# A change to a kernel

A Trainium2 kernel in raw Bass. Each change is traced through the code before it is run; then its result is given, and at the end why.

## The inputs

The reference program's inputs, by name, type and shape:

~~~text
x: float32 [100000, 128]
src: int32 [25000]
dst: int32 [25000]
edge_attr_50: float32 [25000, 50]
edge_weight: float32 [25000]
L0_gnn_W_n2m: float32 [128, 64]
L0_gnn_W_edge: float32 [50, 64]
L0_gnn_W_q: float32 [64, 64]
L0_gnn_b_q: float32 [64]
L0_gnn_W_k: float32 [64, 64]
L0_gnn_b_k: float32 [64]
L0_gnn_W_v: float32 [64, 64]
L0_gnn_b_v: float32 [64]
L0_gnn_W_e: float32 [64, 64]
L0_gnn_W_skip: float32 [64, 64]
L0_gnn_b_skip: float32 [64]
L0_gnn_W_beta: float32 [192, 1]
L0_gnn_W_m2n: float32 [64, 128]
L1_gnn_w1: float32 [128, 128]
L1_gnn_w2: float32 [128, 128]
L1_gnn_b: float32 [128]
~~~

## The kernel

This version passes the check below. Parts that the changes do not touch are left out, as marked.

~~~python
from contextlib import ExitStack
import concourse.bass as bass
from concourse import mybir
F32 = mybir.dt.float32
BF16 = mybir.dt.bfloat16
I32 = mybir.dt.int32
ALU = mybir.AluOpType
ACT = mybir.ActivationFunctionType
AX_X = mybir.AxisListType.X
P = 128
D = 128
DM = 64
R = 50
H = 4
C = DM // H
NJ = 4
GN = NJ * P
U = 4
EPS = 1e-5
TOP = 88.0
FAR = 1e38
LEAD = 60.0
NZ = 3
NP = 1
QSCALE = 1.0 / C ** 0.5
def wait(eng, sem, value):
    if not (isinstance(value, int) and value <= 0):
        eng.wait_ge(sem, value)
def live(k, lag, n):
    return not isinstance(k, int) or 0 <= k - lag < n
def back(k, u, it, lag):
    return k - lag, (u - lag) % U, it + (u - lag) // U
def uses(n, slot):
    return -(-(n - slot) // U)
def run_steps(eng, n, lag, step):
    first, whole = max(1, -(-lag // U)), (n - 1) // U
    for k in range(first * U):
        step(k, k % U, k // U)
    with eng.Fori(first, whole) as it:
        for u in range(U):
            step(it * U + u, u, it)
    for k in range(whole * U, n + lag):
        step(k, k % U, k // U)
def all_steps(n, lag, step):
    for k in range(n + lag):
        step(k, k % U, k // U)
def gnn_kernel(nc, x, xT, src, dst, ea, eaT, ew, w_n2mT, w_edgeT, w_q, b_q, w_k, b_k, w_v, b_v,
               w_e, w_skip, b_skip, w_beta, w_m2n, w_1, w_2, b_1, out):
    N = x.shape[0]
    E = src.shape[1]
    T = -(-E // (P * U)) * U
    EP = P * T
    G = -(-N // (GN * U)) * U
    assert G == T and G * GN - N < GN and EP - E < T
    VLAST = T - (EP - E)
    T2 = T // 2
    T4 = T // NJ
    G1 = T2 // 2
    GC = G1 + 8
    E1 = 8
    UV = 12
    TC = T // 4
    SCANS = H + H * C
    h_tab = nc.dram_tensor("h_tab", (N, D), F32, kind="Internal").ap()
    h_two = nc.dram_tensor("h_two", (GC * GN, D), F32, kind="Internal").ap()
    hd_scr = nc.dram_tensor("hd_scr", (T2, P, 2 * D), F32, kind="Internal").ap()
    dst_tab = nc.dram_tensor("dst_s", (EP + 2, 1), I32, kind="Internal").ap()
    ea_s = nc.dram_tensor("ea_s", (EP, R), F32, kind="Internal").ap()
    ea_t = ea_s.rearrange("(p t) r -> p t r", p=P)
    eaT_s = nc.dram_tensor("eaT_s", (T2, R, 2 * P), F32, kind="Internal").ap()
    src_tab = nc.dram_tensor("src_s", (E, 1), I32, kind="Internal").ap()
    ew_tab = nc.dram_tensor("ew_s", (E, 1), F32, kind="Internal").ap()
    dst_s, src_s, ew_s = (tab.rearrange("n a -> a n") for tab in (dst_tab, src_tab, ew_tab))
    with ExitStack() as ctx:
        def sb(name, shape, dt=F32):
            return ctx.enter_context(nc.sbuf_tensor(name, shape, dt))
        def sem(name):
            return ctx.enter_context(nc.semaphore(name))
        pt = ctx.enter_context(nc.psum_tensor("pt", [P, 2, 512], F32))
        pk = ctx.enter_context(nc.psum_tensor("pk", [P, 2, 512], F32))
        pd = ctx.enter_context(nc.psum_tensor("pd", [P, 2, NJ, 256], F32))
        pd_bank = pd[:, :, :, :].rearrange("p s (b j) n -> p s b (j n)", b=2)
# ... lines 83 to 86 left out
        val = sb("val", [P, H, C, T])
        alpha = sb("alpha", [P, H, T])
        scan_buf = sb("scan_buf", [P, H * (4 * T + 1)])
        def scan_part(first, n):
            return scan_buf[:, H * first:H * (first + n)].rearrange("p (h t) -> p h t", h=H)
        cexp = scan_part(0, T)
# ... lines 93 to 95 left out
        psame = pfar
        ew_t = sb("ew_t", [P, T])
        gidx = sb("gidx", [P, T, 2], I32)
        sidx = sb("sidx", [P, T], I32)
        ring_a = sb("ring_a", [P, U, D])
        ring_b = sb("ring_b", [P, U, D])
        pair = sb("pair", [P, 2, 2 * D])
        carg = pair[:, 0, 0:D]
        ea_in = sb("ea_in", [P, 1, R])
        q_sb = sb("q_sb", [P, 2, DM])
        prod = sb("prod", [P, 2, DM])
        own = sb("own", [P, 5 * D])
        o3 = own[:, 2 * D:4 * D].rearrange("p (i n) -> p i n", i=2)
        xg = sb("xg", [P, U, GN])
        hd_own = own[:, 0:2 * D]
        oT = [ring_b[:, 0, :], ring_b[:, 1, :], own[:, 4 * D:5 * D]]
        mloc = [own[:, 0:2 * (T + 1)].rearrange("p (h t) -> p h t", h=2), sb("mloc_b", [P, 2, T + 1])[:, :, :]]
        decay = own[:, 2 * (T + 1):2 * (T + 1) + H * TC].rearrange("p (h t) -> p h t", h=H)
        hd2 = [ring_a[:, 0:2, :].rearrange("p a f -> p (a f)"), ring_a[:, 2:4, :].rearrange("p a f -> p (a f)"),
               ring_b[:, 2:4, :].rearrange("p a f -> p (a f)"), hd_own]
        stats_b = sb("stats_b", [P, U, 2, 3])
        lv_b = sb("lv_b", [P, U, 2])
        rs_b = sb("rs_b", [P, U, 2])
        nb_b = sb("nb_b", [P, U, 2])
        xgT = scan_buf[:, 0:U * GN].rearrange("p (u n) -> p u n", u=U)
        hpre = sb("hpre", [P, U, GN])
        hpre_b = scan_buf[:, 2 * GN:4 * GN].rearrange("p (u n) -> p u n", u=U)
        hout_own = sb("hout", [P, 2, GN])
# ... lines 124 to 126 left out
        em = sb("em", [P, 2, NJ])
        ep = sb("ep", [P, 2, NJ])
# ... lines 129 to 133 left out
        def rs_of(ju, i):
            return rs[:, ju, i // 2, i % 2:i % 2 + 1]
        def nb_of(ju, i):
            return nb[:, ju, i // 2, i % 2:i % 2 + 1]
        def mean_of(ju, i):
            return stats[:, ju, i // 2, i % 2, 1:2]
        ident = sb("ident", [P, P])
# ... lines 141 to 144 left out
        r_o = sb("r_o", [P, 2, D + 1])
# ... lines 146 to 173 left out
        CH = EP // 8
# ... lines 175 to 186 left out
        keepT = hpre[:, 0, 2 * D:3 * D]
        cumT = hpre[:, 1, 0:P + 1]
        carm = sb("carm", [P, 2 * H])
        fade = sb("fade", [P, 2 * H])
        carn = sb("carn", [P, DM + H])
        S = {n: sem(n) for n in (
            "w_in", "fill_e", "pad_in", "ea_cp", "ea_cp2", "z_cp", "edge_in", "padded", "id0", "id1", "fills", "wprod", "wcopy",
            "rows", "r_o", "rows_in", "dsteps", "issued", "drops", "drop_in", "checked", "ordered",
            "g_all", "g_iota", "g_rank", "ranked", "g_one", "g_ea", "g_out", "g_back", "g_turn",
            "t_a", "xsT_a", "kv_a", "q_a", "v_a", "pr_a", "al_a",
            "mm_d1", "cl_d1", "em_d1", "ep_d1", "be_d1", "pre_d1", "bn_d1", "lv_d1", "rs_d1", "nb_d1", "na_d1",
            "piece_a", "log_a", "sc", "sc_pe", "sc_act",
            "os_b1", "t_b1", "oT_b1", "mm_b1", "cl_b1", "em_b1", "xb_b1", "ep_b1", "be_b1", "pre_b1", "bn_b1",
            "lv_b1", "rs_b1", "h_b1", "na_b1",
            "h_cp", "agg_b2", "run_b2", "t_d2", "hT_d2", "mm_d2", "u_d2", "bn_d2", "lv_d2", "rs_d2", "out_d2", "na_d2",
            "cy_c", "t_c", "tc_c", "mm_c", "u_c", "bn_c", "lv_c", "rs_c", "z_c")}
        ring = {n: [sem(f"{n}{u}") for u in range(U)] for n in (
            "xs_in", "xd_in", "xg_in", "xgT_in", "h_st",
            "hd_st", "h_sc", "hg_in", "z_st", "hd_in", "z_sc")}
        last = T // U * 16
        ring["ea_in"] = [sem(f"ea_in{i}") for i in range(2)]
        UG = U + 2
        GL = U
        hs_in = [sem(f"hs_in{i}") for i in range(UG)]
        n0 = N - GN
        def node0(g):
            return n0 if isinstance(g, int) and g == G - 1 else g * GN
        def rows_of(tab, g):
            b = node0(g)
            if isinstance(b, int):
                return tab[b:b + GN, :].rearrange("(p j) f -> p (j f)", j=NJ)
            return tab[bass.ds(b, GN), :].rearrange("(p j) f -> p (j f)", j=NJ)
        def store_group(eng, tab, st, j, ju):
            if isinstance(j, int) and j == G - 1:
                for q in range(U):
                    eng.wait_ge(ring[st][q], last - (16 if q == ju else 0))
            eng.dma_start(rows_of(tab, j), hout[ju]).then_inc(ring[st][ju], 16)
        val_row = val[:, :, :, :].rearrange("p h c t -> p (h c t)")
        hv_in = [sem(f"hv_in{i}") for i in range(UV)]
        def h_rows(g):
            if g < G1:
                return xg[:, g % U, :]
            i = (g - G1) % UV
            return val_row[:, i * GN:(i + 1) * GN]
        def h_sem(g):
            return ring["hg_in"][g % U] if g < G1 else hv_in[(g - G1) % UV]
        def h_uses(g):
            return 16 * (g // U + 1) if g < G1 else 16 * ((g - G1) // UV + 1)
        def bank_of(g):
            return (g - G1 + 1) % 2 if g >= G1 else 0
        block = ctx.enter_context(nc.Block())
        @block.sync
        def _(sp):
            sp.wait_ge(S["padded"], 1)
            sp.dma_start(dst_s[0:1, 0:1], pad_i[0:1, P - 1:P]).then_inc(S["pad_in"], 16)
            sp.dma_start(dst_s[0:1, 1:E + 1], dst).then_inc(S["pad_in"], 16)
            sp.dma_start(dst_s[0:1, E + 1:EP + 2], pad_i[0:1, 0:EP + 1 - E]).then_inc(S["pad_in"], 16)
            sp.wait_ge(S["fill_e"], 1)
            sp.dma_start(s_int[0:P - 1, :], src[0:1, 0:(P - 1) * T].rearrange("a (p t) -> (a p) t", t=T))\
                .then_inc(S["edge_in"], 16)
            sp.dma_start(s_int[P - 1:P, 0:VLAST], src[0:1, (P - 1) * T:E]).then_inc(S["edge_in"], 16)
            sp.wait_ge(S["pad_in"], 3 * 16)
            for i, shift in enumerate((1, 0, 2)):
# ... lines 250 to 257 left out
            for i in range(3):
                sp.dma_start(bias3[i:i + 1, :], brow_b[0:1, i, :]).then_inc(S["rows_in"], 16)
            sp.wait_ge(S["r_o"], 1)
            sp.dma_start(r_o[DM:P, 1, :], r_o[0:DM, 0, :]).then_inc(S["rows_in"], 16)
            sp.wait_ge(S["ea_cp"], 16)
            sp.wait_ge(S["ordered"], 1)
            def step_a(k, u, it):
                j = k - 2
                if j >= 0 and j % 2 == 0:
                    if j == 2 * E1:
                        sp.wait_ge(S["ea_cp2"], 16)
                    wait(sp, S["kv_a"], j - 2)
                    sp.dma_start(pair[0:R, j // 2 % 2, :], eaT_s[j // 2, :, :]).then_inc(ring["ea_in"][j // 2 % 2], 16)
                if live(k, 0, T):
                    wait(sp, S["pre_d1"], k - U + 1)
                    sp.dma_start(xg[:, u, :], rows_of(x, k)).then_inc(ring["xg_in"][u], 16)
                    wait(sp, S["mm_d1"], k - U + 1)
                    sp.dma_start(xgT[:, u, :], xT[k, :, :]).then_inc(ring["xgT_in"][u], 16)
            all_steps(T, 2, step_a)
            for q in range(U):
                sp.wait_ge(ring["h_st"][q], last)
            def load_h(g):
                if U <= g < G1:
                    sp.wait_ge(S["u_d2"], g - U + 1)
                elif g >= G1 + UV:
                    sp.wait_ge(S["u_d2"], g - UV + 1)
                if g == G1:
                    sp.wait_ge(S["os_b1"], T2)
                if g == GC:
                    for q in range(U):
                        sp.wait_ge(ring["h_sc"][q], 32 * uses(T2, q))
                sp.dma_start(h_rows(g), rows_of(h_two if g < GC else h_tab, g)).then_inc(h_sem(g), 16)
            for g in range(GC):
                sp.dma_start(rows_of(h_two, g), rows_of(h_tab, g)).then_inc(S["h_cp"], 16)
            sp.wait_ge(S["h_cp"], 16 * GC)
            sp.wait_ge(S["mm_d1"], G)
            sp.wait_ge(S["pre_d1"], G)
            for g in range(U):
                load_h(g)
            for s in range(T2 + 5):
# ... lines 298 to 306 left out
            for q in range(U):
                sp.wait_ge(ring["hd_st"][q], 16 * uses(T2, q))
            for q in range(T4):
                u = q % U
# ... lines 311 to 319 left out
        def _(gp):
            gp.memset(ident[:, :], 0.0).then_inc(S["id0"], 1)
            gp.wait_ge(S["id0"], 1)
            gp.affine_select(out=ident[:, :], in_=ident[:, :], compare_op=ALU.not_equal, fill=1.0, base=0,
# ... lines 324 to 326 left out
            with gp.If(unsorted > 0):
                gp.wait_ge(S["z_cp"], 16)
                gp.wait_ge(S["ea_cp"], 16)
                gp.wait_ge(S["ea_cp2"], 16)
                gp.dma_start(dst_all.bitcast(I32), dst_s[0:1, 1:EP + 1].to_broadcast([P, EP])).then_inc(S["g_all"], 16)
                gp.iota(jrow.bitcast(I32), [[1, CH]], base=0, channel_multiplier=0).then_inc(S["g_iota"], 1)
                gp.iota(eidx.bitcast(I32), [[1, T]], base=0, channel_multiplier=T).then_inc(S["g_iota"], 1)
# ... lines 334 to 337 left out
                def send(t, last_row, seen):
# ... lines 339 to 348 left out
                    gp.wait_ge(S["g_one"], 1 + 5 * (t + 1))
                    gp.wait_ge(S["g_ea"], seen + (32 if last_row else 16))
                    gp.sem_inc(S["issued"], 1)
                    for tab, one, i, top in ((src_tab[:, :], one_src.bitcast(I32), 0, top_edge),
# ... lines 353 to 372 left out
                with gp.Fori(0, T2) as q:
                    for i in range(2):
# ... lines 375 to 377 left out
                        gp.dma_start(eaT_s[bass.ds(q, 1), :, i * P:(i + 1) * P].rearrange("a r p -> p (a r)"),
                                     ea_in[:, 0, :], allow_slow_non_contiguous=True).then_inc(S["g_turn"], 16)
                        gp.wait_ge(S["g_turn"], q * 64 + (32 * i + 32))
                gp.wait_ge(S["g_back"], 7 * 16)
            gp.sem_inc(S["ordered"], 1)
            gp.wait_ge(S["dsteps"], 1)
            top_row = gp.to_reg(N - 1)
            for k in range(T):
                u = k % U
                if k >= U:
                    gp.wait_ge(S["t_a"], k - U + 1)
                gp.indirect_dma_start(out=ring_a[:, u, :], out_offset=None, in_=x[:, :],
                                      in_offset=bass.IndirectOffsetOnAxis(ap=gidx[:, k, 0:1], axis=0))\
                    .then_inc(ring["xs_in"][u], 16)
                gp.indirect_dma_start(out=ring_b[:, u, :], out_offset=None, in_=x[:, :],
                                      in_offset=bass.IndirectOffsetOnAxis(ap=gidx[:, k, 1:2], axis=0))\
                    .then_inc(ring["xd_in"][u], 16)
            for q in range(U):
                gp.wait_ge(ring["h_st"][q], last)
            gp.wait_ge(S["h_cp"], 16 * GC)
            for k in range(T2):
                u = k % U
                gp.wait_ge(S["h_b1"], k + 1)
                gp.wait_ge(S["na_b1"], k + 1)
                for i in range(2):
                    gp.indirect_dma_start(out=h_tab[:, :],
                                          out_offset=bass.IndirectOffsetOnAxis(ap=sidx[:, 2 * k + i:2 * k + i + 1], axis=0),
                                          in_=hd2[u][:, i * D:(i + 1) * D], in_offset=None, bounds_check=top_row,
                                          oob_is_err=False).then_inc(ring["h_sc"][u], 16)
            for q in range(U):
                gp.wait_ge(ring["h_sc"][q], 32 * uses(T2, q))
            gp.wait_ge(S["t_a"], T)
            gp.wait_ge(S["mm_b1"], T2)
            for q in range(U):
                gp.wait_ge(ring["hd_st"][q], 16 * uses(T2, q))
            for k in range(T + GL):
                if k < T:
# ... lines 415 to 420 left out
                if j >= 0:
                    gp.wait_ge(hs_in[j % UG], 16 * (j // UG + 1))
                    gp.tensor_tensor(agg[:, j, :], agg[:, j, :], ew_t[:, j:j + 1].to_broadcast([P, D]),
                                     ALU.mult).then_inc(S["agg_b2"], 1)
            for q in range(U):
                gp.wait_ge(ring["z_st"][q], last)
            for k in range(T):
# ... lines 428 to 430 left out
                gp.indirect_dma_start(out=out[:, :],
                                      out_offset=bass.IndirectOffsetOnAxis(ap=sidx[:, k:k + 1], axis=0),
                                      in_=hout[q % U][:, i * D:(i + 1) * D], in_offset=None, bounds_check=top_row,
                                      oob_is_err=False).then_inc(ring["z_sc"][q % U], 16)
        @block.tensor
        def _(pe):
            pe.wait_ge(S["w_in"], 16 * 16)
            pe.matmul(pk[:, 0, 0:3 * DM], n2mT, kvq_w, start=True, stop=True).then_inc(S["wprod"], 1)
            pe.matmul(pk[0:R, 1, 0:DM], edgeT, e_w, start=True, stop=True).then_inc(S["wprod"], 1)
            pe.matmul(pt[0:DM, 0, 0:P], skip_w, n2mT, start=True, stop=True).then_inc(S["wprod"], 1)
            pe.wait_ge(S["wcopy"], 2)
            pe.matmul(pt[:, 1, 0:D + 1], wnsT, r_c[:, :], start=True, stop=True).then_inc(S["wprod"], 1)
            pe.matmul(pd[0:1, 0, 0, 0:D + 1], bskip, r_c[:, :], start=True, stop=True).then_inc(S["wprod"], 1)
            pe.wait_ge(S["wcopy"], 5)
            pe.wait_ge(S["rows_in"], 4 * 16)
            pe.wait_ge(S["id1"], 1)
            for k in range(T + 2):
# ... lines 448 to 459 left out
                if k < T:
# ... lines 461 to 467 left out
                    pe.transpose(pt[:, u % 2, 0:P], ring_b[:, u, :], ident[:, :])
                    pe.transpose(pt[:, u % 2, P:2 * P], ring_a[:, u, :], ident[:, :]).then_inc(S["t_a"], 1)
                    pe.wait_ge(ring["xgT_in"][u], 16 * (k // U + 1))
                    if k > 1:
                        pe.wait_ge(S["pre_d1"], k - 1)
                    for b in range(2):
                        pe.matmul(pd[:, u % 2, 2 * b:2 * b + 2, 0:D + 1], ones3[:, :], bias_x2,
                                  start=True, stop=False)
                        for j in (2 * b, 2 * b + 1):
                            mm = pe.matmul(pd[:, u % 2, j, 0:D + 1], xgT[:, u, j * P:(j + 1) * P], w_sx[:, 0:D + 1],
                                           start=False, stop=j % 2 == 1)
                    mm.then_inc(S["mm_d1"], 1)
            pe.wait_ge(S["sc"], 1)
            pe.transpose(pt[0:H, 0, 0:P], sum_a[:, 0:H], ident[:, :])
            pe.transpose(pt[0:H, 0, P:2 * P], sum_b[:, 0:H], ident[:, :]).then_inc(S["sc_pe"], 1)
            pe.wait_ge(S["sc"], 2)
            pe.transpose(pt[:, 1, 0:H], cumT[0:H, 0:P], ident[0:H, 0:H])
            pe.transpose(pt[:, 1, H:2 * H], cumT[0:H, 1:P + 1], ident[0:H, 0:H]).then_inc(S["sc_pe"], 1)
            pe.wait_ge(S["sc"], 4)
            pe.transpose(pt[0:DM + H, 0, 0:P], sum_a[:, 0:DM + H], ident[:, :])
            pe.transpose(pt[0:DM + H, 0, P:2 * P], sum_b[:, 0:DM + H], ident[:, :]).then_inc(S["sc_pe"], 1)
            pe.wait_ge(S["sc"], 5)
            pe.transpose(pt[:, 1, 0:DM + H], cumT[0:DM + H, 0:P], ident[0:DM + H, 0:DM + H]).then_inc(S["sc_pe"], 1)
            pe.wait_ge(S["sc"], 6)
            def b1_turn(k):
                pe.wait_ge(S["os_b1"], k + 1)
                if k > 0:
                    pe.wait_ge(S["oT_b1"], k)
                pe.transpose(pt[:, 1, 0:P], o3[:, k % 2, :], ident[:, :]).then_inc(S["t_b1"], 1)
            def b1_product(j):
                pe.wait_ge(S["oT_b1"], j + 1)
                if j > 1:
                    pe.wait_ge(S["pre_b1"], j - 1)
                for i in range(2):
                    o = pd_bank[:, j % 2, i, 0:2 * D + 1]
                    pe.matmul(o, ones3[:, :], bias3[:, 0:2 * D + 1], start=True, stop=False)
                    pe.matmul(o, xdT_all[:, 2 * j + i, :], w_sx[:, :], start=False, stop=False)
                    mm = pe.matmul(pd_bank[:, j % 2, i, 0:D + 1], oT[j % 3], r_o[:, i, :], start=False, stop=True)
                mm.then_inc(S["mm_b1"], 1)
            def d2_turn(g):
                pe.wait_ge(h_sem(g), h_uses(g))
                if g == G1:
                    pe.wait_ge(S["oT_b1"], T2)
                elif 0 < g <= G1 + 1:
                    pe.wait_ge(S["hT_d2"], g if g < G1 else g - 1)
                elif g > 0:
                    pe.wait_ge(S["hT_d2"], g - 1)
                for i in range(NJ):
                    mm = pe.transpose(pt[:, bank_of(g), i * P:(i + 1) * P], h_rows(g)[:, i * D:(i + 1) * D], ident[:, :])
                mm.then_inc(S["t_d2"], 1)
            def d2_product(g):
                pe.wait_ge(S["hT_d2"], g + 1)
                if g > 1:
                    pe.wait_ge(S["u_d2"], g - 1)
                pe.matmul(pk[:, g % 2, :].rearrange("p (j f) -> p j f", j=NJ), ones3[:, :], bias_z4,
                          start=True, stop=False)
                for i in range(NJ):
                    mm = pe.matmul(pk[:, g % 2, i * D:(i + 1) * D], xgT[:, g % 2, i * P:(i + 1) * P],
                                   w1_sb[:, :], start=False, stop=i == NJ - 1)
                mm.then_inc(S["mm_d2"], 1)
            b1_turn(0)
            b1_turn(1)
            for s in range(T2):
                b1_product(s)
                if s + 2 < T2:
                    b1_turn(s + 2)
                if s % 2 == 0:
                    d2_turn(s // 2)
                    if s > 0:
                        d2_product(s // 2 - 1)
            for g in range(G1, G + 1):
                if g < G:
                    d2_turn(g)
                d2_product(g - 1)
            def carry_turns():
                pe.wait_ge(S["sc"], 7)
                pe.transpose(pt[:, 0, 0:P], sum_a, ident[:, :])
                pe.transpose(pt[:, 0, P:2 * P], sum_b, ident[:, :]).then_inc(S["sc_pe"], 1)
            def carry_product():
                pe.wait_ge(S["sc"], 8)
                pe.matmul(pt[:, 1, 0:D], cumT[:, 0:P], w2_sb[:, :], start=True, stop=True).then_inc(S["sc_pe"], 1)
            for k in range(T4 + 1):
                if k < T4:
                    u = k % 2
                    pe.wait_ge(ring["hd_in"][k % U], 16 * (k // U + 1))
                    if k > 1:
                        pe.wait_ge(S["tc_c"], k - 1)
                    for i in range(NJ):
                        pe.transpose(pd_bank[:, u, 0, i * P:(i + 1) * P], xg[:, k % U, i * D:(i + 1) * D], ident[:, :])
                    pe.wait_ge(S["run_b2"], NJ * k + NJ - 1)
                    for i in range(NJ):
                        mm = pe.transpose(pd_bank[:, u, 1, i * P:(i + 1) * P], agg[:, NJ * k + i, :], ident[:, :])
                    mm.then_inc(S["t_c"], 1)
                if k == 2:
                    carry_product()
                if k > 0:
# ... lines 564 to 571 left out
                    for i in range(NJ):
                        o = pk[:, j % 2, i * D:(i + 1) * D]
                        pe.matmul(o, xgT[:, j % 2, i * P:(i + 1) * P], w1_sb[:, :], start=False, stop=False)
                        mm = pe.matmul(o, xgT[:, 2 + j % 2, i * P:(i + 1) * P], w2_sb[:, :], start=False,
                                       stop=i == NJ - 1)
                    mm.then_inc(S["mm_c"], 1)
                if k == 1:
                    carry_turns()
        def inv_std(act, spread, per, log_v, r, mv_sem, lv_sem, rs_sem, j):
            wait(act, mv_sem, j + 1)
            act.activation(log_v, spread, ACT.Ln, bias=eps_c[:, 0:1], scale=per).then_inc(lv_sem, 1)
            wait(act, lv_sem, j + 1)
            act.activation(r, log_v, ACT.Exp, scale=-0.5).then_inc(rs_sem, 1)
        def exp_minus(act, e, logit, sign, cl_sem, em_sem, j):
            act.activation(e, logit, ACT.Relu, bias=top_c[:, 0:1], scale=sign).then_inc(cl_sem, 1)
            wait(act, cl_sem, j + 1)
            act.activation(e, e, ACT.Exp, bias=top_c[:, 0:1], scale=-1.0).then_inc(em_sem, 1)
        eps_c = sb("eps_c", [P, 1])
        top_c = sb("top_c", [P, 1])
        @block.scalar
        def _(act):
# ... lines 593 to 618 left out
            def scale_rows(ju, n, first=0):
                for i in range(first, n):
                    ins = act.activation(hout[ju][:, i * D:(i + 1) * D], hpre[:, ju, i * D:(i + 1) * D],
                                         ACT.Identity, bias=nb_of(ju, i), scale=rs_of(ju, i))
                return ins
            act.wait_ge(S["z_cp"], 16)
            def chunk_exps(c):
                cols = slice(c * TC, (c + 1) * TC)
                act.wait_ge(S["log_a"], c + 1)
                act.activation(decay, decay, ACT.Exp)
                act.activation(alpha[:, :, cols], alpha[:, :, cols], ACT.Exp).then_inc(S["sc_act"], 1)
            def step_a(k, u, it):
                c = k // TC - 1
                if 0 <= c < 3 and k % TC == 2 + 5:
                    chunk_exps(c)
                if live(k, 2, T):
# ... lines 635 to 638 left out
                    vo = val[:, :, :, j] if isinstance(j, int) else \
                        val[:, :, :, bass.ds(j, 1)].rearrange("p h c a -> p h (c a)")
                    act.activation(vo, kv, ACT.Copy).then_inc(S["v_a"], 1)
                    act.activation(q_sb[:, ju % 2, :], pk[:, ju % 2, 2 * DM:3 * DM], ACT.Copy).then_inc(S["q_a"], 1)
                if live(k, 0, T):
                    wait(act, S["t_a"], k + 1)
                    wait(act, S["kv_a"], k - 1)
                    act.activation(xT_two[:, k:k + 3:2, :], pt[:, u % 2, 0:2 * P].rearrange("p (a n) -> p a n", a=2),
                                   ACT.Copy).then_inc(S["xsT_a"], 1)
                    wait(act, S["mm_d1"], k + 1)
                    wait(act, S["pre_d1"], k - 1)
# ... lines 650 to 662 left out
                if live(k, 1, T):
                    wait(act, S["lv_d1"], j + 1)
                    act.activation(rs[:, ju, :, :], lv[:, ju, :, :], ACT.Exp, scale=-0.5).then_inc(S["rs_d1"], 1)
                if live(k, 4, T):
                    g, gu, _ = back(k, u, it, 4)
                    wait(act, S["na_d1"], g + 1)
                    store_group(act, h_tab, "h_st", g, gu)
            all_steps(T, 4, step_a)
            chunk_exps(3)
            act.wait_ge(S["sc"], 3)
            act.activation(fade[:, :], fade[:, :], ACT.Exp)
            act.activation(cexp[:, :, :], cexp[:, :, :], ACT.Exp).then_inc(S["sc_act"], 1)
            def b1_evict(k):
                act.wait_ge(S["t_b1"], k + 1)
                if k > 2:
                    act.wait_ge(S["mm_b1"], k - 2)
                act.activation(oT[k % 3], pt[:, 1, 0:P], ACT.Copy).then_inc(S["oT_b1"], 1)
            def b1_gate(j):
                act.wait_ge(S["mm_b1"], j + 1)
                if j > 1:
                    act.wait_ge(S["pre_b1"], j - 1)
                exp_minus(act, em[:, j % 2, 0:2], pd_bank[:, j % 2, :, D], 1.0, S["cl_b1"], S["em_b1"], j)
                act.activation(pair[:, j % 2, :].rearrange("p (i f) -> p i f", i=2),
                               pd_bank[:, j % 2, :, D + 1:2 * D + 1], ACT.Copy).then_inc(S["xb_b1"], 1)
            def b1_rows(j):
                ju = j % U
                act.wait_ge(S["h_b1"], j + 1)
                if j >= U:
                    act.wait_ge(ring["h_sc"][ju], 32 * (j // U))
                    act.wait_ge(ring["hd_st"][ju], 16 * (j // U))
                for i in range(NP):
                    ins = act.activation(hd2[ju][:, i * D:(i + 1) * D], hpre_b[:, ju, i * D:(i + 1) * D],
                                         ACT.Identity, bias=nb_b[:, ju, i:i + 1], scale=rs_b[:, ju, i:i + 1])
                ins.then_inc(S["na_b1"], 1)
            def d2_evict(g):
                act.wait_ge(S["t_d2"], g + 1)
                if g > 1:
                    act.wait_ge(S["mm_d2"], g - 1)
                act.activation(xgT[:, g % 2, :], pt[:, bank_of(g), :], ACT.Copy).then_inc(S["hT_d2"], 1)
            def d2_rows(g):
                act.wait_ge(S["out_d2"], g + 1)
                if g >= U:
                    act.wait_ge(ring["z_st"][g % U], 16 * (g // U))
                scale_rows(g % U, NZ).then_inc(S["na_d2"], 1)
            def d2_store(g):
                act.wait_ge(S["na_d2"], g + 1)
                store_group(act, out, "z_st", g, g % U)
            def d2_spread(g):
                inv_std(act, stats[:, g % U, :, :, 2], 1.0 / D, lv[:, g % U, :, :], rs[:, g % U, :, :],
                        S["bn_d2"], S["lv_d2"], S["rs_d2"], g)
            act.wait_ge(S["sc"], 6)
            b1_evict(0)
            b1_evict(1)
            for s in range(T2 + 3):
                if s < T2:
                    b1_gate(s)
                if s + 2 < T2:
                    b1_evict(s + 2)
                if 0 <= s - 3:
                    b1_rows(s - 3)
                if 0 <= s - 1 < T2:
                    j = s - 1
                    inv_std(act, stats_b[:, j % U, :, 2], 1.0 / D, lv_b[:, j % U, :], rs_b[:, j % U, :],
# ... lines 726 to 735 left out
            def c_evict(k):
                u = k % 2
                act.wait_ge(S["t_c"], k + 1)
                if k > 1:
                    act.wait_ge(S["mm_c"], k - 1)
                else:
                    act.wait_ge(S["mm_d2"], G - 1 + k)
                act.activation(xgT[:, u, :], pd_bank[:, u, 0, :], ACT.Copy)
                act.activation(xgT[:, 2 + u, :], pd_bank[:, u, 1, :], ACT.Copy).then_inc(S["tc_c"], 1)
            for g in range(G1, G + 5):
                if g < G:
# ... lines 747 to 763 left out
        def _(dve):
            chain = [0]
            s_ch = sem("chain")
            def link(ins):
                chain[0] += 1
                ins.then_inc(s_ch, 1)
                dve.wait_ge(s_ch, chain[0])
# ... lines 771 to 855 left out
            def pair_stats(ju, pairs):
                for i in range(pairs):
                    two = hpre[:, ju, 2 * i * D:2 * (i + 1) * D].rearrange("p (j f) -> p f j", j=2)
                    ins = dve.bn_stats(stats[:, ju, i, :, :].rearrange("p j s -> p (j s)"), two)
                return ins
            def neg_mean(ju, pairs):
                return dve.scalar_tensor_tensor(out=nb[:, ju, 0:pairs, :], in0=stats[:, ju, 0:pairs, :, 1],
                                                scalar=-1.0, in1=rs[:, ju, 0:pairs, :], op0=ALU.mult, op1=ALU.mult)
            def normalise(to, pieces, ju, n, first=0):
                for i in range(first, n):
                    ins = dve.tensor_scalar(to(i), pieces(i), mean_of(ju, i), rs_of(ju, i),
                                            ALU.subtract, ALU.mult)
                return ins
            pieces = [0]
            def piece_done(ins):
                pieces[0] += 1
                ins.then_inc(S["piece_a"], 1)
            def last_piece():
                wait(dve, S["piece_a"], pieces[0])
            def local_max(c, h):
                m = mloc[h // 2]
                return dve.tensor_tensor_scan(m[:, h % 2, 1 + c * TC:1 + (c + 1) * TC], far[:, c * TC:(c + 1) * TC],
                                              alpha[:, h, c * TC:(c + 1) * TC],
                                              m[:, h % 2, c * TC:c * TC + 1] if c else -FAR, ALU.add, ALU.max)
            def below_max(c, two):
                a, b = c * TC, (c + 1) * TC
                al = alpha[:, 2 * two:2 * two + 2, a:b]
                dve.tensor_tensor(al, al, mloc[two][:, :, a + 1:b + 1], ALU.subtract)
                return dve.tensor_tensor(decay[:, 2 * two:2 * two + 2, :], mloc[two][:, :, a:b],
                                         mloc[two][:, :, a + 1:b + 1], ALU.subtract)
            def cut_runs(c):
                return dve.tensor_tensor(decay, decay, far[:, c * TC:(c + 1) * TC].rearrange("p (a t) -> p a t", a=1)
                                         .to_broadcast([P, H, TC]), ALU.add)
            def weigh(c, i, n):
                h, q = i // n, i % n
                w = C // n
                vh = val[:, h, q * w:(q + 1) * w, c * TC:(c + 1) * TC]
                return dve.tensor_tensor(vh, vh, alpha[:, h, c * TC:(c + 1) * TC].rearrange("p (a t) -> p a t", a=1)
                                         .to_broadcast([P, w, TC]), ALU.mult)
            def run_scan(c, i):
                a, b = c * TC, (c + 1) * TC
                h = i if i < H else (i - H) // C
                row = alpha[:, h, :] if i < H else val[:, h, (i - H) % C, :]
                return dve.tensor_tensor_scan(row[:, a:b], decay[:, h, :], row[:, a:b],
                                              row[:, a - 1:a] if c else 0.0, ALU.mult, ALU.add)
# ... lines 901 to 967 left out
            for i in range(2):
                dve.tensor_copy(sum_a[:, 2 * i:2 * i + 2], mloc[i][:, :, T])
            dve.tensor_copy(sum_b[:, 0:H], pfar[:, T - 1:T].to_broadcast([P, H])).then_inc(S["sc"], 1)
            below_max(3, 0)
            link(below_max(3, 1))
# ... lines 973 to 976 left out
            dve.tensor_tensor_scan(cumT[0:H, 1:P + 1], keepT[0:H, :], pt[0:H, 0, 0:P], -FAR, ALU.add, ALU.max)\
                .then_inc(S["sc"], 1)
            dve.wait_ge(S["v_a"], T)
            dve.wait_ge(S["sc_act"], 4)
# ... lines 981 to 994 left out
            dve.tensor_tensor(cexp[:, :, :], pfar[:, :].rearrange("p (a t) -> p a t", a=1).to_broadcast([P, H, T]),
                              cexp[:, :, :], ALU.subtract).then_inc(S["sc"], 1)
            for i in range(SCANS):
                ins = run_scan(3, i)
# ... lines 999 to 1004 left out
            dve.tensor_copy(sum_b[:, 0:DM].rearrange("p (h c) -> p h c", h=H), keep4.to_broadcast([P, H, C]))
            dve.tensor_copy(sum_b[:, DM:DM + H], fade[:, H:2 * H]).then_inc(S["sc"], 1)
            dve.memset(cumT[0:DM + H, 0:1], 0.0)
            dve.wait_ge(S["sc_pe"], 3)
            link(dve.tensor_copy(keepT[0:DM + H, :], pt[0:DM + H, 0, P:2 * P]))
            dve.tensor_tensor_scan(cumT[0:DM + H, 1:P + 1], keepT[0:DM + H, :], pt[0:DM + H, 0, 0:P], 0.0,
                                   ALU.mult, ALU.add).then_inc(S["sc"], 1)
            for q in range(U):
                dve.wait_ge(ring["h_st"][q], last)
            dve.wait_ge(S["sc_pe"], 4)
            link(dve.tensor_copy(carn[:, :], pt[:, 1, 0:DM + H]))
            for h in range(H):
                ins = dve.scalar_tensor_tensor(out=alpha[:, h, :], in0=cexp[:, h, :], scalar=carn[:, DM + h:DM + h + 1],
                                               in1=alpha[:, h, :], op0=ALU.mult, op1=ALU.add)
            link(ins)
            dve.reciprocal(alpha[:, :, :], alpha[:, :, :])
            for h in range(H):
                for c in range(C):
                    ins = dve.scalar_tensor_tensor(out=val[:, h, c, :], in0=cexp[:, h, :],
                                                   scalar=carn[:, h * C + c:h * C + c + 1], in1=val[:, h, c, :],
                                                   op0=ALU.mult, op1=ALU.add)
            ins.then_inc(S["sc"], 1)
            dve.wait_ge(S["sc"], 6)
            dve.tensor_tensor_scan(psame[:, :], same[:, :], same[:, :], 1.0, ALU.min, ALU.min)
            def b1_gather_o(k):
                if k > 1:
                    dve.wait_ge(S["t_b1"], k - 1)
                dve.tensor_tensor(o3[:, k % 2, :].rearrange("p (i h c) -> p h c i", i=2, h=H),
                                  val[:, :, :, 2 * k:2 * k + 2],
                                  alpha[:, :, 2 * k:2 * k + 2].rearrange("p h (a i) -> p h a i", a=1)
                                  .to_broadcast([P, H, C, 2]), ALU.mult).then_inc(S["os_b1"], 1)
            def b1_mix(j):
                ju = j % U
                dve.wait_ge(S["em_b1"], j + 1)
                dve.tensor_scalar(ep[:, j % 2, 0:2], em[:, j % 2, 0:2], 1.0, None, ALU.add).then_inc(S["ep_b1"], 1)
                dve.wait_ge(S["ep_b1"], j + 1)
                dve.reciprocal(beta[:, j % 2, 0:2], ep[:, j % 2, 0:2]).then_inc(S["be_b1"], 1)
                dve.wait_ge(S["xb_b1"], j + 1)
                if j >= U:
                    dve.wait_ge(S["h_b1"], j - U + 1)
                    dve.wait_ge(S["na_b1"], j - U + 1)
                dve.wait_ge(S["be_b1"], j + 1)
                for i in range(2):
                    ins = dve.scalar_tensor_tensor(out=hpre_b[:, ju, i * D:(i + 1) * D], in0=pd_bank[:, j % 2, i, 0:D],
                                                   scalar=beta[:, j % 2, i:i + 1],
                                                   in1=pair[:, j % 2, i * D:(i + 1) * D], op0=ALU.mult, op1=ALU.add)
                ins.then_inc(S["pre_b1"], 1)
                dve.wait_ge(S["pre_b1"], j + 1)
                dve.bn_stats(stats_b[:, ju, :, :].rearrange("p j s -> p (j s)"),
                             hpre_b[:, ju, :].rearrange("p (j f) -> p f j", j=2)).then_inc(S["bn_b1"], 1)
            def b1_rows(j):
                ju = j % U
                dve.wait_ge(S["rs_b1"], j + 1)
                dve.scalar_tensor_tensor(out=nb_b[:, ju, :], in0=stats_b[:, ju, :, 1], scalar=-1.0, in1=rs_b[:, ju, :],
                                         op0=ALU.mult, op1=ALU.mult)
                if j >= U:
                    dve.wait_ge(ring["h_sc"][ju], 32 * (j // U))
                    dve.wait_ge(ring["hd_st"][ju], 16 * (j // U))
                for i in range(NP, 2):
                    ins = dve.tensor_scalar(hd2[ju][:, i * D:(i + 1) * D], hpre_b[:, ju, i * D:(i + 1) * D],
                                            stats_b[:, ju, i, 1:2], rs_b[:, ju, i:i + 1], ALU.subtract, ALU.mult)
                ins.then_inc(S["h_b1"], 1)
            def run_sum(t):
                dve.wait_ge(S["agg_b2"], t + 1)
                if t > 1:
                    dve.wait_ge(S["run_b2"], t - 1)
                if t > 0:
                    dve.scalar_tensor_tensor(out=agg[:, t, :], in0=agg[:, t - 1, :], scalar=same[:, t:t + 1],
                                             in1=agg[:, t, :], op0=ALU.mult, op1=ALU.add).then_inc(S["run_b2"], 1)
            def d2_relu(j):
                ju = j % U
                if j >= U:
                    dve.wait_ge(S["out_d2"], j - U + 1)
                    dve.wait_ge(S["na_d2"], j - U + 1)
                dve.wait_ge(S["mm_d2"], j + 1)
                dve.wait_ge(h_sem(j), h_uses(j))
                dve.scalar_tensor_tensor(out=hpre[:, ju, :], in0=pk[:, j % 2, :], scalar=0.0, in1=h_rows(j),
                                         op0=ALU.max, op1=ALU.add).then_inc(S["u_d2"], 1)
            def d2_rows(g):
                gu = g % U
                dve.wait_ge(S["rs_d2"], g + 1)
                neg_mean(gu, NJ // 2)
                if g >= U:
                    dve.wait_ge(ring["z_st"][gu], 16 * (g // U))
                normalise(lambda i: hout[gu][:, i * D:(i + 1) * D],
                          lambda i: hpre[:, gu, i * D:(i + 1) * D], gu, NJ, NZ).then_inc(S["out_d2"], 1)
            def d2_stats(j):
                dve.wait_ge(S["u_d2"], j + 1)
                pair_stats(j % U, NJ // 2).then_inc(S["bn_d2"], 1)
            for s in range(3):
                b1_gather_o(s)
            for s in range(T2 + 2):
                if s + 3 < T2:
                    b1_gather_o(s + 3)
                if 0 <= s - 1 < T2:
                    b1_mix(s - 1)
                if 0 <= s - 2:
                    b1_rows(s - 2)
                g = s // 2
                if s < T2 and s % 2 == 0 and g >= 2:
                    d2_stats(g - 2)
                elif s < T2 and s % 2 == 1:
                    if g >= 1:
                        d2_relu(g - 1)
                    if g >= 3:
                        d2_rows(g - 3)
            d2_stats(G1 - 2)
            done = 0
            def last_sums():
                for t in range(done, T):
                    run_sum(t)
                dve.wait_ge(S["na_d2"], G - 2)
                dve.wait_ge(S["run_b2"], T - 1)
                dve.tensor_copy(sum_a, agg[:, T - 1, :])
                dve.tensor_copy(sum_b, psame[:, T - 1:T].to_broadcast([P, D])).then_inc(S["sc"], 1)
            for g in range(G1, G + 3):
                ready = max(0, T * (min(g, G) - G1) // (G - G1) - 6)
# ... lines 1122 to 1135 left out
            dve.tensor_tensor_scan(cumT[:, 1:P + 1], keepT, pt[:, 0, 0:P], 0.0, ALU.mult, ALU.add)\
                .then_inc(S["sc"], 1)
            dve.wait_ge(S["sc_pe"], 6)
            link(dve.tensor_copy(carg, pt[:, 1, 0:D]))
# ... lines 1140 to 1169 left out
_OUT = ((100000, 128), "float32")
def kernel(**inputs):
# ... lines 1172 to 1197 left out
    args = {k: nc.dram_tensor(f"in_{k}", v.shape, _mybir.dt.from_np(v.dtype), kind="ExternalInput").ap()
            for k, v in arrays.items()}
    out = nc.dram_tensor("out_z", _OUT[0], _mybir.dt.from_np(_np.dtype(_OUT[1])), kind="ExternalOutput").ap()
# ... lines 1201 to 1204 left out
~~~

## The check

Each version is built for the chip and then run in the instruction-level simulator with its race detector on. The run must end, and the outputs must be finite and agree with the reference within bounds. A version can fail by a data race, a semaphore race, a deadlock, NaN or inf, wrong values, a read of memory that it has not written, or a refusal by the build. The simulator fills memory that was never written with NaN and refuses most reads of bytes that still belong to an earlier tile.

## Change 1, to the kernel above

~~~diff
--- before.py
+++ after.py
@@ -18,6 +18,7 @@
 U = 4
 EPS = 1e-5
 TOP = 88.0
+CAP = 1e38
 FAR = 1e38
 LEAD = 60.0
 NZ = 3
@@ -59,6 +60,7 @@
     GC = G1 + 8
     E1 = 8
     UV = 12
+    HD = 2
     TC = T // 4
     SCANS = H + H * C
     h_tab = nc.dram_tensor("h_tab", (N, D), F32, kind="Internal").ap()
@@ -105,10 +107,12 @@
         q_sb = sb("q_sb", [P, 2, DM])
         prod = sb("prod", [P, 2, DM])
         own = sb("own", [P, 5 * D])
-        o3 = own[:, 2 * D:4 * D].rearrange("p (i n) -> p i n", i=2)
         xg = sb("xg", [P, U, GN])
         hd_own = own[:, 0:2 * D]
-        oT = [ring_b[:, 0, :], ring_b[:, 1, :], own[:, 4 * D:5 * D]]
+        o_two = [ring_b[:, 0:2, :].rearrange("p a f -> p (a f)"), own[:, 2 * D:4 * D]]
+        o_rows = val[:, :, :, :].rearrange("p h c t -> p (h c) t")
+        def oT(k):
+            return o_two[k // 2 % 2][k % 2 * DM:(k % 2 + 1) * DM, :]
         mloc = [own[:, 0:2 * (T + 1)].rearrange("p (h t) -> p h t", h=2), sb("mloc_b", [P, 2, T + 1])[:, :, :]]
         decay = own[:, 2 * (T + 1):2 * (T + 1) + H * TC].rearrange("p (h t) -> p h t", h=H)
         hd2 = [ring_a[:, 0:2, :].rearrange("p a f -> p (a f)"), ring_a[:, 2:4, :].rearrange("p a f -> p (a f)"),
@@ -196,7 +200,7 @@
             "t_a", "xsT_a", "kv_a", "q_a", "v_a", "pr_a", "al_a",
             "mm_d1", "cl_d1", "em_d1", "ep_d1", "be_d1", "pre_d1", "bn_d1", "lv_d1", "rs_d1", "nb_d1", "na_d1",
             "piece_a", "log_a", "sc", "sc_pe", "sc_act",
-            "os_b1", "t_b1", "oT_b1", "mm_b1", "cl_b1", "em_b1", "xb_b1", "ep_b1", "be_b1", "pre_b1", "bn_b1",
+            "scaled", "t_b1", "oT_b1", "mm_b1", "em_b1", "xb_b1", "ep_b1", "be_b1", "pre_b1", "bn_b1",
             "lv_b1", "rs_b1", "h_b1", "na_b1",
             "h_cp", "agg_b2", "run_b2", "t_d2", "hT_d2", "mm_d2", "u_d2", "bn_d2", "lv_d2", "rs_d2", "out_d2", "na_d2",
             "cy_c", "t_c", "tc_c", "mm_c", "u_c", "bn_c", "lv_c", "rs_c", "z_c")}
@@ -234,6 +238,9 @@
             return 16 * (g // U + 1) if g < G1 else 16 * ((g - G1) // UV + 1)
         def bank_of(g):
             return (g - G1 + 1) % 2 if g >= G1 else 0
+        def over_sum(eng, h):
+            return eng.tensor_tensor(val[:, h, :, :], val[:, h, :, :],
+                                     alpha[:, h, :].rearrange("p (a t) -> p a t", a=1).to_broadcast([P, C, T]), ALU.mult)
         block = ctx.enter_context(nc.Block())
         @block.sync
         def _(sp):
@@ -282,7 +289,7 @@
                 elif g >= G1 + UV:
                     sp.wait_ge(S["u_d2"], g - UV + 1)
                 if g == G1:
-                    sp.wait_ge(S["os_b1"], T2)
+                    sp.wait_ge(S["t_b1"], T2)
                 if g == GC:
                     for q in range(U):
                         sp.wait_ge(ring["h_sc"][q], 32 * uses(T2, q))
@@ -392,6 +399,9 @@
                 gp.indirect_dma_start(out=ring_b[:, u, :], out_offset=None, in_=x[:, :],
                                       in_offset=bass.IndirectOffsetOnAxis(ap=gidx[:, k, 1:2], axis=0))\
                     .then_inc(ring["xd_in"][u], 16)
+            gp.wait_ge(S["sc"], 6)
+            for h in range(HD, H):
+                over_sum(gp, h).then_inc(S["scaled"], 1)
             for q in range(U):
                 gp.wait_ge(ring["h_st"][q], last)
             gp.wait_ge(S["h_cp"], 16 * GC)
@@ -488,12 +498,13 @@
             pe.transpose(pt[0:DM + H, 0, P:2 * P], sum_b[:, 0:DM + H], ident[:, :]).then_inc(S["sc_pe"], 1)
             pe.wait_ge(S["sc"], 5)
             pe.transpose(pt[:, 1, 0:DM + H], cumT[0:DM + H, 0:P], ident[0:DM + H, 0:DM + H]).then_inc(S["sc_pe"], 1)
-            pe.wait_ge(S["sc"], 6)
+            pe.wait_ge(S["sc"], 7)
             def b1_turn(k):
-                pe.wait_ge(S["os_b1"], k + 1)
                 if k > 0:
                     pe.wait_ge(S["oT_b1"], k)
-                pe.transpose(pt[:, 1, 0:P], o3[:, k % 2, :], ident[:, :]).then_inc(S["t_b1"], 1)
+                for i in range(2):
+                    mm = pe.transpose(pt[0:DM, 1, i * P:(i + 1) * P], o_rows[:, :, 2 * k + i], ident[:, :])
+                mm.then_inc(S["t_b1"], 1)
             def b1_product(j):
                 pe.wait_ge(S["oT_b1"], j + 1)
                 if j > 1:
@@ -502,7 +513,7 @@
                     o = pd_bank[:, j % 2, i, 0:2 * D + 1]
                     pe.matmul(o, ones3[:, :], bias3[:, 0:2 * D + 1], start=True, stop=False)
                     pe.matmul(o, xdT_all[:, 2 * j + i, :], w_sx[:, :], start=False, stop=False)
-                    mm = pe.matmul(pd_bank[:, j % 2, i, 0:D + 1], oT[j % 3], r_o[:, i, :], start=False, stop=True)
+                    mm = pe.matmul(pd_bank[:, j % 2, i, 0:D + 1], oT(j)[:, i * P:(i + 1) * P], r_o[j % 2 * DM:(j % 2 + 1) * DM, j % 2, :], start=False, stop=True)
                 mm.then_inc(S["mm_b1"], 1)
             def d2_turn(g):
                 pe.wait_ge(h_sem(g), h_uses(g))
@@ -540,11 +551,11 @@
                     d2_turn(g)
                 d2_product(g - 1)
             def carry_turns():
-                pe.wait_ge(S["sc"], 7)
+                pe.wait_ge(S["sc"], 8)
                 pe.transpose(pt[:, 0, 0:P], sum_a, ident[:, :])
                 pe.transpose(pt[:, 0, P:2 * P], sum_b, ident[:, :]).then_inc(S["sc_pe"], 1)
             def carry_product():
-                pe.wait_ge(S["sc"], 8)
+                pe.wait_ge(S["sc"], 9)
                 pe.matmul(pt[:, 1, 0:D], cumT[:, 0:P], w2_sb[:, :], start=True, stop=True).then_inc(S["sc_pe"], 1)
             for k in range(T4 + 1):
                 if k < T4:
@@ -674,14 +685,14 @@
             act.activation(cexp[:, :, :], cexp[:, :, :], ACT.Exp).then_inc(S["sc_act"], 1)
             def b1_evict(k):
                 act.wait_ge(S["t_b1"], k + 1)
-                if k > 2:
-                    act.wait_ge(S["mm_b1"], k - 2)
-                act.activation(oT[k % 3], pt[:, 1, 0:P], ACT.Copy).then_inc(S["oT_b1"], 1)
+                if k > 3:
+                    act.wait_ge(S["mm_b1"], k - 3)
+                act.activation(oT(k), pt[0:DM, 1, 0:2 * P], ACT.Copy).then_inc(S["oT_b1"], 1)
             def b1_gate(j):
                 act.wait_ge(S["mm_b1"], j + 1)
                 if j > 1:
                     act.wait_ge(S["pre_b1"], j - 1)
-                exp_minus(act, em[:, j % 2, 0:2], pd_bank[:, j % 2, :, D], 1.0, S["cl_b1"], S["em_b1"], j)
+                act.activation(em[:, j % 2, 0:2], pd_bank[:, j % 2, :, D], ACT.Exp, scale=-1.0).then_inc(S["em_b1"], 1)
                 act.activation(pair[:, j % 2, :].rearrange("p (i f) -> p i f", i=2),
                                pd_bank[:, j % 2, :, D + 1:2 * D + 1], ACT.Copy).then_inc(S["xb_b1"], 1)
             def b1_rows(j):
@@ -710,7 +721,7 @@
             def d2_spread(g):
                 inv_std(act, stats[:, g % U, :, :, 2], 1.0 / D, lv[:, g % U, :, :], rs[:, g % U, :, :],
                         S["bn_d2"], S["lv_d2"], S["rs_d2"], g)
-            act.wait_ge(S["sc"], 6)
+            act.wait_ge(S["sc"], 7)
             b1_evict(0)
             b1_evict(1)
             for s in range(T2 + 3):
@@ -1017,26 +1028,25 @@
                 ins = dve.scalar_tensor_tensor(out=alpha[:, h, :], in0=cexp[:, h, :], scalar=carn[:, DM + h:DM + h + 1],
                                                in1=alpha[:, h, :], op0=ALU.mult, op1=ALU.add)
             link(ins)
-            dve.reciprocal(alpha[:, :, :], alpha[:, :, :])
+            dve.reciprocal(alpha[:, :, :], alpha[:, :, :]).then_inc(S["sc"], 1)
+            dve.wait_ge(S["sc"], 6)
+            link(dve.tensor_tensor(cexp[:, :, :], cexp[:, :, :], alpha[:, :, :], ALU.mult))
             for h in range(H):
+                if h < HD:
+                    link(over_sum(dve, h))
+                else:
+                    dve.wait_ge(S["scaled"], h - HD + 1)
                 for c in range(C):
                     ins = dve.scalar_tensor_tensor(out=val[:, h, c, :], in0=cexp[:, h, :],
                                                    scalar=carn[:, h * C + c:h * C + c + 1], in1=val[:, h, c, :],
                                                    op0=ALU.mult, op1=ALU.add)
             ins.then_inc(S["sc"], 1)
-            dve.wait_ge(S["sc"], 6)
+            dve.wait_ge(S["sc"], 7)
             dve.tensor_tensor_scan(psame[:, :], same[:, :], same[:, :], 1.0, ALU.min, ALU.min)
-            def b1_gather_o(k):
-                if k > 1:
-                    dve.wait_ge(S["t_b1"], k - 1)
-                dve.tensor_tensor(o3[:, k % 2, :].rearrange("p (i h c) -> p h c i", i=2, h=H),
-                                  val[:, :, :, 2 * k:2 * k + 2],
-                                  alpha[:, :, 2 * k:2 * k + 2].rearrange("p h (a i) -> p h a i", a=1)
-                                  .to_broadcast([P, H, C, 2]), ALU.mult).then_inc(S["os_b1"], 1)
             def b1_mix(j):
                 ju = j % U
                 dve.wait_ge(S["em_b1"], j + 1)
-                dve.tensor_scalar(ep[:, j % 2, 0:2], em[:, j % 2, 0:2], 1.0, None, ALU.add).then_inc(S["ep_b1"], 1)
+                dve.tensor_scalar(ep[:, j % 2, 0:2], em[:, j % 2, 0:2], CAP, 1.0, ALU.min, ALU.add).then_inc(S["ep_b1"], 1)
                 dve.wait_ge(S["ep_b1"], j + 1)
                 dve.reciprocal(beta[:, j % 2, 0:2], ep[:, j % 2, 0:2]).then_inc(S["be_b1"], 1)
                 dve.wait_ge(S["xb_b1"], j + 1)
@@ -1091,11 +1101,7 @@
             def d2_stats(j):
                 dve.wait_ge(S["u_d2"], j + 1)
                 pair_stats(j % U, NJ // 2).then_inc(S["bn_d2"], 1)
-            for s in range(3):
-                b1_gather_o(s)
             for s in range(T2 + 2):
-                if s + 3 < T2:
-                    b1_gather_o(s + 3)
                 if 0 <= s - 1 < T2:
                     b1_mix(s - 1)
                 if 0 <= s - 2:
~~~

### Trace

1. The diff, hunk by hunk.
 - `CAP = 1e38` and `HD = 2` are new constants.
 - `o3` goes. `oT` becomes a function over `o_two`, which is `ring_b[:, 0:2, :]` and `own[:, 2D:4D]`, split into halves of 64 partitions. `o_rows` views `val` as [128, 64, T].
 - Semaphores: `os_b1` and `cl_b1` go, `scaled` comes.
 - `over_sum(eng, h)` multiplies `val[:, h]` by `alpha[:, h]` in place.
 - SP: `load_h(G1)` waits on `t_b1` instead of `os_b1`.
 - GpSimd: waits for `sc` 6, then runs `over_sum` for heads 2 and 3.
 - PE: `sc` thresholds 6, 7, 8 become 7, 8, 9. `b1_turn` makes two 64-partition transposes. `b1_product` uses K=64 operands.
 - ACT: `b1_evict` copies 64 x 256, with lag 4. The gate is one Exp. The start waits for `sc` 7.
 - DVE: the reciprocal increments `sc`, `cexp` and `val` are scaled, `b1_gather_o` goes, `ep` gets a min.

2. Sizes. N = 100000 gives G = T = 196, so T2 = 98, G1 = 49, TC = 49. `val` holds 64·196 = 12544 floats per partition. `own` holds 640. No new tensor is allocated, so space does not grow.

3. Does the new algebra hold? Before: (val + cexp·carn) · r, with r the reciprocal in `alpha`. Now: `cexp` becomes cexp·r, `val` becomes val·r, and the last operation adds cexp·r·carn. That is the same value. The denominator is itself cexp·carn + alpha, so a carried term stays bounded after division.

4. DVE order. `dve.reciprocal(...).then_inc(S["sc"], 1)` is followed by `dve.wait_ge(S["sc"], 6)`, so the `cexp` product reads finished reciprocals. The Trainium skill's VectorE page warns that DRAIN does not make a same-engine read after write safe. Here `link` waits after the `cexp` product and after each `over_sum(dve, h)`, before the dependent `scalar_tensor_tensor`. The RAW pairs are closed.

5. Counting `sc`. The printed code used 5 before the carry matrix and 6 after `val`. Now the reciprocal makes 6 and the last `val` operation 7. `last_sums` makes 8 and the later scan 9. `carry_turns` waits 8 and `carry_product` waits 9. PE and ACT start b1 at 7. All printed waits match.

6. Do GpSimd and DVE collide in `val`? GpSimd starts after `sc` 6, which follows every `run_scan` on DVE. It writes heads 2 and 3. DVE meanwhile writes heads 0 and 1 and only reads `alpha`. For head 2 DVE waits `scaled` 1, for head 3 `scaled` 2 (h - HD + 1). While DVE works on head 2, GpSimd may be in head 3, which is disjoint. The GPSIMD page's stale-read case needs one Pool instruction to read another's output; the two here touch different heads. All operands are SBUF, legal for GpSimd.

7. Can that wait deadlock? GpSimd reaches it after the last gather, which needs `t_a` only. DVE reaches `sc` 6 through `h_st`, `sc_pe` 4 and `v_a`, fed by ACT, PE and the gathers already issued. Then DVE needs `scaled`, which GpSimd supplies. No cycle shows.

8. `b1_turn`: `o_rows[:, :, 2 * k + i]` is [128, 64] with step 196, transposed to `pt[0:64, 1, i*128:...]`. Two outputs fill 256 floats of the 512-float bank. For k = 97 the columns are 194 and 195, in range. PE started after `sc` 7, and DVE had seen `scaled` 2 before it, so GpSimd's heads are ordered too. `pe.wait_ge(S["oT_b1"], k)` makes the previous copy finish before bank 1 is written again. `d2_turn` uses bank 0 for g < 49; g = 49 takes bank 1 after `oT_b1` 98.

9. oT slots. k = 0: ring_b partitions 0..63; k = 1: ring_b 64..127; k = 2 and 3: own halves; k = 4: ring_b low again. At k = 4 ACT waits `mm_b1` 1, which is product 0. At k = 97 (own high) it waits 94, product 93, the previous user. The slots close.

10. Does `own[:, 256:512]` still belong to someone? `mloc` covers 0..393 and `decay` 394..589. Both are used by DVE before `sc` 6, and `decay` also by ACT's own earlier Exp. ACT now writes there instead of DVE, but only after `sc` 7. `hd_own` is 0..255 and `hd2[2]` is ring_b 2:4, so both are disjoint.

11. The product. Formerly `r_o[:, i, :]` met 128 rows, i selecting which edge's half counts. Now j parity selects: even uses `r_o[0:DM, 0, :]`, odd uses `r_o[DM:P, 1, :]`. SP copies the second from the first, and PE waits `rows_in` 64, covering that copy. Weights are the same 64 x 129, and the row order (h c) matches. Operand starts are both 0 or both 64, as the TensorE page demands of row tiles.

12. Row tiles in one bank: the PSUM page warns of different row tiles writing one bank together. The K=64 product follows a K=128 product using all rows, and the next group goes to another bank. Only ones3 (K=128) opens a bank, again followed by K=128. ACT's copy from partitions 0..63 to 64..127 starts on a quadrant boundary.

13. The gate: `em` = exp(-logit), then min CAP, plus 1, reciprocal. An overflow above 88 would be capped to 1e38, finite. Infinity could stand in `em` only for extreme logits, which normalised model data hardly gives. Reuse of `em[j % 2]` is covered by `pre_b1` j - 1. No ACT read after write remains, so dropping `cl_b1` removes nothing needed.

14. Reuse of `val` by loads: `load_h(49)` waits `t_b1` 98, after the last reader. Could it block earlier work? Turn 97 comes at PE s = 95 and needs h load 47 at most, issued before load 49. The store dependence reaches DVE rows 91, that is `hd_st` of row 87, as the old `os_b1` 98 did. SP's loop lines are left out, so the exact place of the load is not printed. The printed demands do not grow past it.

15. Removed gather: its waits on `t_b1` guarded `o3` alone. Names `os_b1`, `cl_b1`, `o3` do not recur in printed lines.

16. Forecast: a pass. The riskiest new access is GpSimd's in-place scaling of `val` beside DVE, closed by `dve.wait_ge(S["scaled"], h - HD + 1)` and the start at `sc` 6. What remains uncertain is unprinted use of `own` or `sc`, and the odd-row tile at partition 64.

Verdict before the run: it passes the check (chance of passing: 85 in 100).

### Result

The version produced NaN or inf.

~~~text
NonfiniteError: dt.float32@pd_set+1152:[[2048, 128], [512, 2]]_acted has 1 nonfinite elements, 0.390625%
~~~

## Trying a fix

The message names `pd_set+1152` with `[[2048, 128], [512, 2]]` and `_acted`. Offset 1152 is 1024 + 128, so the operand is `pd_bank[:, 1, :, D]`: the two gate logits per partition of an odd `j`, read in `b1_gate`. One nonfinite value in 256 is the 0.390625%. The changed line takes `ACT.Exp` of the negated logit directly, and fp32 overflows once a logit lies below about -88.7. Step 13 saw that infinity but left it to `CAP`, whose minimum on DVE comes only after the activation has produced it. `exp_minus` held the exponent at `TOP = 88.0` before Exp. The repair must bound the argument first. Restoring that call with its `cl_b1` handshake is the least way, since clamping on DVE would add a cross-engine round trip.

~~~diff
--- before.py
+++ after.py
@@ -201,5 +201,5 @@
             "mm_d1", "cl_d1", "em_d1", "ep_d1", "be_d1", "pre_d1", "bn_d1", "lv_d1", "rs_d1", "nb_d1", "na_d1",
             "piece_a", "log_a", "sc", "sc_pe", "sc_act",
-            "scaled", "t_b1", "oT_b1", "mm_b1", "em_b1", "xb_b1", "ep_b1", "be_b1", "pre_b1", "bn_b1",
+            "scaled", "t_b1", "oT_b1", "mm_b1", "cl_b1", "em_b1", "xb_b1", "ep_b1", "be_b1", "pre_b1", "bn_b1",
             "lv_b1", "rs_b1", "h_b1", "na_b1",
             "h_cp", "agg_b2", "run_b2", "t_d2", "hT_d2", "mm_d2", "u_d2", "bn_d2", "lv_d2", "rs_d2", "out_d2", "na_d2",
@@ -693,5 +693,5 @@
                 if j > 1:
                     act.wait_ge(S["pre_b1"], j - 1)
-                act.activation(em[:, j % 2, 0:2], pd_bank[:, j % 2, :, D], ACT.Exp, scale=-1.0).then_inc(S["em_b1"], 1)
+                exp_minus(act, em[:, j % 2, 0:2], pd_bank[:, j % 2, :, D], 1.0, S["cl_b1"], S["em_b1"], j)
                 act.activation(pair[:, j % 2, :].rearrange("p (i f) -> p i f", i=2),
                                pd_bank[:, j % 2, :, D + 1:2 * D + 1], ACT.Copy).then_inc(S["xb_b1"], 1)
~~~

Relu of logit plus 88 is never negative, so the second activation computes Exp of at most 88, which is finite in fp32. The wait on `cl_b1` orders its read of `em` after the Relu write, and `pre_b1` still guards slot reuse. One semaphore returns where `os_b1` stays removed, so the total equals that of the passing kernel. The minimum with `CAP` is harmless. Later faults in the new `val` scaling or the odd-row tile could still show. A pass is likely. Chance of passing: 84 in 100.

The patched version passed the check.

The run confirms the clamp before Exp, and with it the whole version passes in the simulator; the patched version was not run on a chip. The patch cures the fault and gives up the one-activation gate, with its second activation and wait on `cl_b1` back. The rest of the change stays. `CAP` in `b1_mix` is now needless and could go too.

## Why change 1 failed

The deciding rule is the check's own: outputs must be finite, and the run shows that it also stops at an inf on the way. Before the change, `exp_minus` kept Exp's result at or below e^88, about 1.65e38, whatever the logit.

On a chip (not run), inf would likely be cut to 1e38 and `beta` would be about 1e-38, the right gate limit. So likely only the checker objects.

The trace in hindsight. Step 13 reached the place and dismissed it: "Infinity could stand in `em` only for extreme logits, which normalised model data hardly gives." No printed line bounds `pd_bank[:, j % 2, :, D]`. It is a raw sum of bias, `xdT_all` and `oT(j)` products, and the normalisation (`bn_stats`) comes after the gate.

The step also took "capped to 1e38, finite" as closing the matter, though DVE applies that cap only after waiting on `em_b1`. Two printed things pointed there: the removed `exp_minus` bounded its argument with `top_c`, and the new `CAP` serves only values of `em` above 1e38. The step weighed dropping `cl_b1` as an ordering matter and not the clamp lost with it.

Step 9 names one slot wrongly: for k = 97, `o_two[k // 2 % 2]` is `o_two[0]`, so the slot is ring_b's high half and not "own high". The wait it gives, for product 93, is still the right one, because k = 93 used that same slot. These counts hold on recounting: `sc` 6 to 9, the cycle of four `oT` slots, `mloc` 0..393 and `decay` 394..589. Step 12 argues the row tiles by inference, and the patched version keeps those lines and passes.

To carry over. When a clamp before an Exp is replaced by a min after it, check whether the Exp's own result can overflow for an input that no printed line bounds. Under a check that rejects inf on the way, a later cap does not help.
